# A change to a kernel

A Trainium2 kernel in Tile for eight cores. Each change is traced through the code before it is run; then its result is given, and at the end why.

## The inputs

From the reference program:

~~~python
kernel_name = 'mk_recurrent_d1_jaxref_r4_7fe1a6'
~~~

The reference program's inputs, by name, type and shape, before any split over the cores:

~~~text
L0_attn_u: bfloat16 [8, 1024, 256]
L0_attn_in_proj_w: bfloat16 [1156, 256]
L0_attn_conv_w: bfloat16 [640, 4]
L0_attn_conv_b: bfloat16 [640]
L0_attn_dt_bias: bfloat16 [4]
L0_attn_A_log: bfloat16 [4]
L0_attn_D: bfloat16 [4]
L0_attn_rms_w: bfloat16 [512]
L0_attn_out_w: bfloat16 [256, 512]
L0_ffn_gate_w: bfloat16 [16, 256]
L0_ffn_w_gate: bfloat16 [16, 256, 128]
L0_ffn_w_up: bfloat16 [16, 256, 128]
L0_ffn_w_down: bfloat16 [16, 128, 256]
L0_ffn_ws_gate: bfloat16 [256, 128]
L0_ffn_ws_up: bfloat16 [256, 128]
L0_ffn_ws_down: bfloat16 [128, 256]
~~~

## The kernel

This version passes the check below.

~~~python
from contextlib import ExitStack
import concourse.bass as bass
import concourse.tile as tile
from concourse import mybir
from concourse.libnrt import (
    PhysicalAddress,
    get_dma_mask_from_physical,
    logical_to_physical_core_id,
)
AF = mybir.ActivationFunctionType
OP = mybir.AluOpType
BF = mybir.dt.bfloat16
F32 = mybir.dt.float32
I32 = mybir.dt.int32
U32 = mybir.dt.uint32
AX = mybir.AxisListType
ET = mybir.EngineType
L = 1024
H = 256
NH = 4
E = 16
CUT = 5
CAPS = (128, 80)
NS = [E * n for n in CAPS]
PIECES = [(0, 2), (2, 4), (4, 6), (6, 8)]
def input_shard_spec():
    return {"L0_attn_u": (("core_a", "core_b", "hbm"), None, None)}
def kernel(tc, ins, outs):
    nc = tc.nc
    out = outs[0]
    u = ins["L0_attn_u"]
    V, S, G, T = nc.vector, nc.scalar, nc.gpsimd, nc.tensor
    order = mybir.DependencyInfo(mybir.DependencyClass.NoSync, mybir.DependencyReason.DATA)
    def after(inst, dep):
        tc.add_manual_dep(inst.ins, dep.ins.name, order, reason="engine order")
    with (
        tc.tile_pool(name="const", bufs=1) as cp,
        tc.tile_pool(name="work", bufs=2) as wp,
        tc.tile_pool(name="xp", bufs=3) as xp,
        tc.tile_pool(name="rp", bufs=1) as rp,
        tc.tile_pool(name="yp", bufs=3) as yp4,
        tc.tile_pool(name="ps", bufs=6, space=bass.MemoryType.PSUM) as pp,
        tc.tile_pool(name="pst", bufs=2, space=bass.MemoryType.PSUM) as pt,
        tc.manual_schedule(),
    ):
        def mm():
            return pp.tile([128, 512], F32, name="mm")
        def tpb():
            return pt.tile([128, 1024], BF, name="tpb")
        def shared_slot(name, n):
            return rp.tile([128, n], BF, name=name)[:]
        wi = ins["L0_attn_in_proj_w"]
        x = cp.tile([128, 8, H], BF, name="x")
        small = cp.tile([20, H], BF, name="small")
        cw = cp.tile([128, 5, 4], BF, name="cw")
        hv = cp.tile([128, 3, NH], BF, name="hv")
        winp = shared_slot("r4b", 2304).rearrange("p (e h) -> p e h", h=H)
        cbT = cp.tile([128, 5], BF, name="cbT")
        ow = cp.tile([128, 2, 512], BF, name="ow")
        rmsw = cp.tile([128, 4], BF, name="rmsw")
        W = cp.tile([128, E + 1, 3, 256], BF, name="W")
        xs = [nc.dram_tensor(f"xs{i}", [NS[i], H], BF) for i in range(2)]
        eo = [nc.dram_tensor(f"eo{i}", [NS[i], H], BF) for i in range(2)]
        Lm = cp.tile([128, 8, NH, 128], BF, name="Lm")
        zz = cp.tile([128, H], BF, name="zz")
        ones = cp.tile([128, 128], BF, name="ones")
        V.memset(ones[:], 1.0)
        V.memset(zz[:].bitcast(U32), 0)
        for c in range(0, 8, 2):
            (nc.sync, nc.scalar)[c // 2 % 2].dma_start(
                out=x[:, c : c + 2, :],
                in_=u[0, c * 128 : (c + 2) * 128, :].rearrange("(c p) h -> p c h", p=128),
            )
        nc.scalar.dma_start(out=cw[:], in_=ins["L0_attn_conv_w"][:, :].rearrange("(e p) k -> p e k", p=128))
        nc.sync.dma_start(out=small[0:16, :], in_=ins["L0_ffn_gate_w"][:, :])
        nc.sync.dma_start(out=small[16:20, :], in_=wi[1152:1156, :])
        nc.sync.dma_start(out=winp[:, 4:9, :], in_=wi[512:1152, :].rearrange("(e p) h -> p e h", p=128))
        for i, nm in enumerate(("dt_bias", "A_log")):
            nc.sync.dma_start(out=hv[:, i, :], in_=ins["L0_attn_" + nm][:].partition_broadcast(128))
        nc.sync.dma_start(out=winp[:, 0:4, :], in_=wi[0:512, :].rearrange("(e p) h -> p e h", p=128))
        for i in range(2):
            nc.sync.dma_start(out=xs[i][:, :].rearrange("(p b) h -> p b h", p=128), in_=zz[:, None, :].broadcast_to([128, NS[i] // 128, H]))
        nc.sync.dma_start(out=hv[:, 2, :], in_=ins["L0_attn_D"][:].partition_broadcast(128))
        nc.sync.dma_start(out=cbT[:], in_=ins["L0_attn_conv_b"][:].rearrange("(e p) -> p e", p=128))
        for i, sh in enumerate(("gate", "up")):
            nc.sync.dma_start(out=W[:, E, i], in_=ins["L0_ffn_ws_" + sh][:, :].rearrange("(p k) m -> p (k m)", k=2))
            nc.sync.dma_start(out=W[:, 0:E, i], in_=ins["L0_ffn_w_" + sh][:].rearrange("e (p k) m -> p e (k m)", k=2))
        nc.sync.dma_start(out=rmsw[:], in_=ins["L0_attn_rms_w"][:].rearrange("(c p) -> p c", p=128))
        nc.sync.dma_start(out=ow[:], in_=ins["L0_attn_out_w"][:, :].rearrange("(o p) c -> p o c", p=128))
        ident = cp.tile([128, 128], BF, name="ident")
        tri = cp.tile([128, 128], BF, name="tri")
        ustr = cp.tile([128, 128], BF, name="ustr")
        slt = cp.tile([128, 128], BF, name="slt")
        zb = cp.tile([128, 128], BF, name="zb")
        hm = cp.tile([128, 8], F32, name="hm")
        eps5 = cp.tile([128, 1], F32, name="eps5")
        V.memset(eps5[:], 1e-5)
        V.memset(zb[:], 0.0)
        LT = cp.tile([128, 4, 128], BF, name="LT")
        rhsL = cp.tile([128, 2, 8, 128], BF, name="rhsL")
        Csp = cp.tile([128, 4, 2, 4, 8], BF, name="Csp")
        pj = shared_slot("pj", 5 * (L + 3)).rearrange("p (e i) -> p e i", e=5)
        CT0 = cp.tile([128, L], BF, name="CT0")
        BwZ, Ss = [], []
        for i in range(2):
            BwZ.append(cp.tile([128, NH, 128], BF, name=f"BwZ{i}"))
        for i in range(7):
            Ss.append(cp.tile([128, NH, 128], BF, name=f"S{i}"))
        V.memset(Csp[:], 0.0)
        V.memset(LT[0:32], 1.0)
        V.memset(pj[:, :, 0:3], 0.0)
        V.memset(hm[:], -0.5)
        capc = cp.tile([1, 2], F32, name="capc")
        for i in range(2):
            V.memset(capc[:, i : i + 1], CAPS[i] + 0.5)
        V.memset(CT0[64:128, :], 0.0)
        for i in range(2):
            V.memset(BwZ[i][:, :, 0:64], 0.0)
        ioe = cp.tile([128, E], F32, name="ioe")
        off1 = cp.tile([128, 8, E], F32, name="off1")
        base1 = cp.tile([1, 8, E], BF, name="base1")
        G.affine_select(out=ident[:], in_=ones[:], pattern=[[-1, 128]], compare_op=OP.is_equal, fill=0.0, base=0, channel_multiplier=1)
        G.affine_select(out=slt[:], in_=ones[:], pattern=[[1, 128]], compare_op=OP.is_gt, fill=0.0, base=0, channel_multiplier=-1)
        G.iota(ioe[:], pattern=[[1, E]], base=0, channel_multiplier=0, allow_small_or_imprecise_dtypes=True)
        for n, cs in zip(CAPS, (slice(0, CUT), slice(CUT, 8))):
            G.iota(off1[:, cs], pattern=[[0, cs.stop - cs.start], [n, E]], base=n, channel_multiplier=0, allow_small_or_imprecise_dtypes=True)
            G.iota(base1[:, cs], pattern=[[0, cs.stop - cs.start], [n, E]], base=0, channel_multiplier=0, allow_small_or_imprecise_dtypes=True)
        G.affine_select(out=tri[:], in_=ones[:], pattern=[[1, 128]], compare_op=OP.is_ge, fill=0.0, base=0, channel_multiplier=-1)
        G.affine_select(out=ustr[:], in_=ones[:], pattern=[[-1, 128]], compare_op=OP.is_gt, fill=0.0, base=0, channel_multiplier=1)
        sel3 = cp.tile([64, 3, 8], F32, name="sel3")
        for r in (0, 32):
            G.affine_select(out=sel3[r : r + 32], in_=ones[r : r + 32, 0:24].rearrange("p (k a) -> p k a", k=3), pattern=[[-8, 3], [-1, 8]], compare_op=OP.is_equal, fill=0.0, base=0, channel_multiplier=1)
        sel = cp.tile([64, 8], BF, name="sel")
        G.tensor_tensor(out=sel3[:, 0], in0=sel3[:, 0], in1=sel3[:, 1], op=OP.add)
        G.tensor_tensor(out=sel[:], in0=sel3[:, 0], in1=sel3[:, 2], op=OP.add)
        selb = cp.tile([64, 8, 128], BF, name="selb")
        G.tensor_copy(out=selb[:], in_=sel[:, :, None].broadcast_to([64, 8, 128]))
        mA = cp.tile([64, 128], BF, name="mA")
        mB = cp.tile([64, 128], BF, name="mB")
        A2 = cp.tile([64, 128], BF, name="A2")
        G.affine_select(out=A2[:], in_=ones[0:64, :], pattern=[[1, 128]], compare_op=OP.is_ge, fill=0.0, base=0, channel_multiplier=-2)
        G.affine_select(out=mA[:], in_=A2[:], pattern=[[-1, 128]], compare_op=OP.is_ge, fill=0.0, base=1, channel_multiplier=2)
        G.affine_select(out=mB[:], in_=zb[0:64, :], pattern=[[1, 128]], compare_op=OP.is_ge, fill=-32768.0, base=0, channel_multiplier=-2)
        G.tensor_copy(out=LT[64:128], in_=mA[:, None, :].broadcast_to([64, 4, 128]))
        for i in range(2):
            G.tensor_copy(out=rhsL[64:128, i], in_=mB[:, None, :].broadcast_to([64, 8, 128]))
        dg = cp.tile([128, 20, 128], BF, name="dg")
        DI = cp.tile([128, NH, 128], BF, name="DI")
        st = cp.tile([128, 8, 6], F32, name="st")
        mv = cp.tile([128, 8, 2], F32, name="mv")
        rstd = cp.tile([128, 8], F32, name="rstd")
        nmean = cp.tile([128, 8], F32, name="nmean")
        xT = shared_slot("r4", 2048).rearrange("p (a b) -> p a b", a=2)
        xn = shared_slot("r4c", 2048).rearrange("p (c h) -> p c h", h=H)
        xnT = cp.tile([128, 2, L], BF, name="xnT")
        WT = cp.tile([128, 2, 1152], BF, name="WT")
        gdT = cp.tile([128, 2, 20], BF, name="gdT")
        for c in range(9):
            if c < 8:
                V.bn_stats(out=st[:, c, :], in_=x[:, c, :])
            if c > 0:
                V.bn_aggr(out=mv[:, c - 1, :], in_=st[:, c - 1, :])
        V.tensor_scalar(out=nmean[:], in0=mv[:, :, 0], scalar1=-1.0, scalar2=None, op0=OP.mult)
        S.activation(rstd[:, 0:1], eps5[:], AF.Sqrt)
        def transpose_tokens(src, dst, q, copy):
            ps = tpb()
            for hh in range(2):
                for c in range(4):
                    T.transpose(ps[:, (hh * 4 + c) * 128 : (hh * 4 + c + 1) * 128], src[:, q * 4 + c, hh::2], ident[:])
            copy(out=dst[:, :, q * 512 : (q + 1) * 512], in_=ps[:].rearrange("p (a b) -> p a b", a=2))
        transpose_tokens(x, xT, 0, S.copy)
        ps = tpb()
        for hh in range(2):
            T.transpose(ps[:, hh * 20 : hh * 20 + 20], small[:, hh::2], ident[0:20, 0:20])
        S.copy(out=gdT[:], in_=ps[:, 0:40].rearrange("p (a b) -> p a b", a=2))
        S.activation(rstd[:], mv[:, :, 1], AF.Sqrt, bias=eps5[:])
        transpose_tokens(x, xT, 1, S.copy)
        V.reciprocal(out=rstd[:], in_=rstd[:])
        for c in (0, 5, 1, 6, 2, 7, 3, 4):
            (V if c < 5 else G).tensor_scalar(out=xn[:, c, :], in0=x[:, c, :], scalar1=nmean[:, c : c + 1], scalar2=rstd[:, c : c + 1], op0=OP.add, op1=OP.mult)
        def weights(e0, ne, copy):
            ps = tpb()
            for hh in range(2):
                for e in range(ne):
                    T.transpose(ps[:, (hh * ne + e) * 128 : (hh * ne + e + 1) * 128], winp[:, e0 + e, hh::2], ident[:])
            copy(out=WT[:, :, e0 * 128 : (e0 + ne) * 128], in_=ps[:, 0 : 256 * ne].rearrange("p (a b) -> p a b", a=2))
        G.affine_select(out=dg[:], in_=cw[:].rearrange("p e k -> p (e k)")[:, :, None].broadcast_to([128, 20, 128]), pattern=[[0, 20], [-1, 128]], compare_op=OP.is_equal, fill=0.0, base=0, channel_multiplier=1)
        G.affine_select(out=DI[:], in_=hv[:, 2, :, None].broadcast_to([128, NH, 128]), pattern=[[0, NH], [-1, 128]], compare_op=OP.is_equal, fill=0.0, base=0, channel_multiplier=1)
        weights(7, 2, S.copy)
        sgps = mm()
        for hh in range(2):
            T.matmul(sgps[:, 0:16], lhsT=ones[:], rhs=gdT[:, hh, 0:16], start=(hh == 0), stop=(hh == 1))
        lps = mm()
        for c in range(8):
            for hh in range(2):
                T.matmul(lps[:, c * E : (c + 1) * E], lhsT=xT[:, hh, c * 128 : (c + 1) * 128], rhs=gdT[:, hh, 0:16], start=(hh == 0), stop=(hh == 1))
        lg = cp.tile([128, 8, E], F32, name="lg")
        V.tensor_tensor(out=lg[:], in0=sgps[:, None, 0:16].broadcast_to([128, 8, E]), in1=nmean[:, :, None].broadcast_to([128, 8, E]), op=OP.mult)
        V.tensor_tensor(out=lg[:], in0=lg[:], in1=lps[:, 0:128].rearrange("p (c e) -> p c e", c=8), op=OP.add)
        mx = cp.tile([128, 8, 8], F32, name="mx")
        ix = cp.tile([128, 8, 8], U32, name="ix")
        for c in range(8):
            V.max(out=mx[:, c, :], in_=lg[:, c, :])
        for c in range(8):
            V.max_index(out=ix[:, c, :], in_max=mx[:, c, :], in_values=lg[:, c, :])
        ixf = cp.tile([128, 8, 2], F32, name="ixf")
        V.tensor_copy(out=ixf[:], in_=ix[:, :, 0:2])
        oh = cp.tile([128, 2, 8, E], BF, name="oh")
        for k in range(2):
            V.tensor_tensor(out=oh[:, k], in0=ioe[:, None, :].broadcast_to([128, 8, E]), in1=ixf[:, :, k : k + 1].broadcast_to([128, 8, E]), op=OP.is_equal)
        ohf = cp.tile([128, 2, 8, E], F32, name="ohf")
        msk = cp.tile([128, 8, E], BF, name="msk")
        V.tensor_tensor(out=msk[:], in0=oh[:, 0], in1=oh[:, 1], op=OP.add)
        transpose_tokens(xn, xnT, 0, S.copy)
        transpose_tokens(xn, xnT, 1, S.copy)
        weights(4, 3, S.copy)
        dps = mm()
        for c in range(8):
            for hh in range(2):
                T.matmul(dps[:, c * NH : (c + 1) * NH], lhsT=xnT[:, hh, c * 128 : (c + 1) * 128], rhs=gdT[:, hh, 16:20], start=(hh == 0), stop=(hh == 1))
        dtr = cp.tile([128, 8, NH], F32, name="dtr")
        V.tensor_tensor(out=dtr[:], in0=dps[:, 0:32].rearrange("p (c h) -> p c h", c=8), in1=hv[:, None, 0, :].broadcast_to([128, 8, NH]), op=OP.add)
        sg = cp.tile([128, 8, 2], F32, name="sg")
        V.tensor_tensor(out=sg[:], in0=mx[:, :, 0:2], in1=rstd[:, :, None].broadcast_to([128, 8, 2]), op=OP.mult)
        V.tensor_scalar(out=sg[:], in0=sg[:], scalar1=-87.0, scalar2=None, op0=OP.max)
        def in_proj(e, q, copy):
            ps = mm()
            for hh in range(2):
                T.matmul(ps[:], lhsT=WT[:, hh, 512 + e * 128 : 640 + e * 128], rhs=xnT[:, hh, q * 512 : (q + 1) * 512], start=(hh == 0), stop=(hh == 1))
            copy(out=pj[:, e, 3 + q * 512 : 3 + (q + 1) * 512], in_=ps[:])
        rps = mm()
        nps = mm()
        def rank_matmuls():
            T.matmul(rps[:, 0:128], lhsT=slt[:], rhs=msk[:].rearrange("p c e -> p (c e)"), start=True, stop=False, skip_group_check=True)
            T.matmul(rps[:, 0:128], lhsT=ones[0:1, :], rhs=base1[:].rearrange("p c e -> p (c e)"), start=False, stop=False, skip_group_check=True)
            for c in range(7):
                end = CUT if c < CUT else 8
                if c + 1 < end:
                    T.matmul(rps[:, (c + 1) * E : end * E].rearrange("p (c e) -> p c e", e=E), lhsT=ones[:], rhs=msk[:, c, None, :].broadcast_to([128, end - 1 - c, E]), start=False, stop=(c == 6), skip_group_check=True)
            for q, cs in enumerate((range(CUT), range(CUT, 8))):
                for c in cs:
                    T.matmul(nps[:, q * E : (q + 1) * E], lhsT=ones[:], rhs=msk[:, c, :], start=(c == cs[0]), stop=(c == cs[-1]))
        rank_matmuls()
        S.activation(dtr[:], dtr[:], AF.Softplus)
        ea = cp.tile([128, NH], F32, name="ea")
        S.activation(ea[:], hv[:, 1, :], AF.Exp)
        S.activation(sg[:], sg[:], AF.Exp, scale=-1.0)
        in_proj(4, 0, S.copy)
        rk = cp.tile([128, 8, E], F32, name="rk")
        rkp = rps[:, 0:128].rearrange("p (c e) -> p c e", c=8)
        V.tensor_tensor(out=rk[:], in0=rkp, in1=off1[:], op=OP.is_ge)
        V.scalar_tensor_tensor(out=rk[:], in0=rk[:], scalar=8192.0, in1=rkp, op0=OP.mult, op1=OP.add)
        rk2 = cp.tile([128, 2, 8, E], F32, name="rk2")
        V.tensor_tensor(out=rk2[:], in0=oh[:], in1=rk[:, None].broadcast_to([128, 2, 8, E]), op=OP.mult)
        posf = cp.tile([128, 2, 8], F32, name="posf")
        V.reduce_sum(out=posf[:], in_=rk2[:], axis=AX.X)
        pos = cp.tile([128, 2, 8], I32, name="pos")
        V.tensor_copy(out=pos[:], in_=posf[:])
        for i in range(2):
            V.tensor_scalar(out=rhsL[32:64, i], in0=selb[32:64], scalar1=-1.0, scalar2=None, op0=OP.mult)
        dta = cp.tile([128, 8, NH], F32, name="dta")
        V.tensor_tensor(out=dta[:], in0=dtr[:], in1=ea[:, None, :].broadcast_to([128, 8, NH]), op=OP.mult)
        V.tensor_scalar(out=dta[:], in0=dta[:], scalar1=-1.0, scalar2=-87.0, op0=OP.mult, op1=OP.max)
        dap = cp.tile([128, 2, 32], BF, name="dap")
        V.tensor_copy(out=dap[:, 0], in_=dta[:].rearrange("p c h -> p (c h)"))
        V.tensor_tensor(out=dap[:, 1], in0=dta[:].rearrange("p c h -> p (c h)"), in1=dap[:, 0], op=OP.subtract)
        for c in range(8):
            for k in range(2):
                i = G.indirect_dma_start(out=xs[int(c >= CUT)][:, :], out_offset=bass.IndirectOffsetOnAxis(ap=pos[:, k, c : c + 1], axis=0), in_=xn[:, c, :], in_offset=None, oob_is_err=False)
                if c not in (0, CUT) or k > 0:
                    tc.declare_no_dep(i.ins, group=f"sc{int(c >= CUT)}", reason="distinct rows")
                tc.add_to_no_dep_group(f"sc{int(c >= CUT)}", i.ins)
        in_proj(4, 1, S.copy)
        in_proj(0, 0, S.copy)
        cps = mm()
        for i, w in ((2, tri), (0, ustr), (1, ones)):
            for part in range(2):
                T.matmul(cps[:, i * 32 : (i + 1) * 32], lhsT=w[:], rhs=dap[:, part], start=(part == 0), stop=(part == 1))
        cum = cps[:, 64:96].rearrange("p (q a) -> p q a", q=4)
        r1 = cp.tile([128, 4, 8], F32, name="r1")
        V.tensor_copy(out=Csp[:, :, :, 0, :], in_=cum[:, :, None, :].broadcast_to([128, 4, 2, 8]))
        V.tensor_tensor(out=r1[:], in0=cum, in1=Csp[:, :, 0, 0, :], op=OP.subtract)
        V.tensor_copy(out=Csp[:, :, :, 1, :], in_=r1[:, :, None, :].broadcast_to([128, 4, 2, 8]))
        V.tensor_tensor(out=Csp[:, :, :, 2, :], in0=r1[:, :, None, :].broadcast_to([128, 4, 2, 8]), in1=Csp[:, :, :, 1, :], op=OP.subtract)
        V.tensor_copy(out=ohf[:], in_=oh[:])
        top = cp.tile([1, 2], F32, name="top")
        V.reduce_max(out=top[:], in_=nps[0:1, 0 : 2 * E].rearrange("p (q e) -> p q e", q=2), axis=AX.X)
        V.tensor_tensor(out=top[:], in0=top[:], in1=capc[:], op=OP.is_gt)
        over = cp.tile([1, 1], I32, name="over")
        V.reduce_max(out=over[:], in_=top[:], axis=AX.X)
        posg = cp.tile([128, 2, 8], I32, name="posg")
        V.tensor_copy(out=posg[:], in_=pos[:])
        in_proj(1, 0, S.copy)
        dec = cp.tile([128, 2, 8, NH], F32, name="dec")
        ec16 = cp.tile([128, 32], BF, name="ec16")
        S.activation(ec16[:], cps[:, 64:96], AF.Exp)
        S.activation(dec[:].rearrange("p a c h -> p (a c h)"), cps[:, 0:64], AF.Exp)
        wz = []
        weights(0, 4, lambda out, in_: wz.append((out, in_)))
        in_proj(2, 0, S.copy)
        ps = tpb()
        T.transpose(ps[0:32, 512:640], ec16[:], ident[:])
        for q in range(4):
            T.transpose(ps[0:64, q * 128 : (q + 1) * 128], Csp[:, q].rearrange("p d k a -> p (d k a)"), ident[:])
        segT = cp.tile([32, 512], BF, name="segT")
        V.tensor_copy(out=segT[:], in_=ps[0:32, 0:512])
        S.copy(out=LT[32:64].rearrange("p q i -> p (q i)"), in_=ps[32:64, 0:512])
        def seg_mask(q, a=0, b=8):
            V.tensor_tensor(out=rhsL[0:32, q % 2, a:b], in0=selb[0:32, a:b], in1=segT[:, None, q * 128 : (q + 1) * 128].broadcast_to([32, b - a, 128]), op=OP.mult)
        seg_mask(0, 0, 4)
        seg_mask(0, 4, 8)
        seg_mask(1)
        ecT = cp.tile([32, 128], BF, name="ecT")
        S.copy(out=ecT[:], in_=ps[0:32, 512:640])
        ecd = nc.dram_tensor("ecd", [32, 128], BF)
        nc.sync.dma_start(out=ecd[:, :], in_=ecT[:])
        nc.sync.dma_start(out=W[:, E, 2], in_=ins["L0_ffn_ws_down"][:, :])
        nc.sync.dma_start(out=W[:, 0:E, 2], in_=ins["L0_ffn_w_down"][:].rearrange("e p h -> p e h"))
        ecb = cp.tile([128, 8, NH, 128], BF, name="ecb")
        in_proj(3, 0, S.copy)
        for c in range(8):
            ps = mm()
            T.matmul(ps[:], lhsT=LT[:, c // 2, :], rhs=rhsL[:, c // 2 % 2, (c % 2) * 4 : (c % 2) * 4 + 4, :].rearrange("p a i -> p (a i)"), start=True, stop=True)
            S.activation(Lm[:, c].rearrange("p h i -> p (h i)"), ps[:], AF.Exp)
            if c in (1, 3):
                seg_mask(c // 2 + 2)
            if c % 2:
                in_proj(c // 2, 1, V.tensor_copy)
        NG = 8
        xbs, xts, ams = {}, {}, {}
        def ex_load(g):
            n = CAPS[g // 4]
            xbs[g] = xp.tile([128, 4, H], BF, name="xb")
            r = g % 4 * 4 * n
            nc.sync.dma_start(out=xbs[g][0:n], in_=xs[g // 4][r : r + 4 * n, :].rearrange("(b p) h -> p b h", p=n))
        for g in range(3):
            ex_load(g)
        nc.sync.dma_start(out=ecb[:].rearrange("p c h i -> p (c h i)"), in_=ecd[:, :].flatten().partition_broadcast(128))
        ye = cp.tile([128, 4096], BF, name="ye")[:].rearrange("p (c k h) -> p c k h", c=8, k=2)
        Wf = W[:].rearrange("p e w m -> p (e w m)")
        some = nc.values_load(over[0:1, 0:1], min_val=0, max_val=1, skip_runtime_bounds_check_because="a comparison")
        with tc.If(some > 0):
            V.memset(ye[:], 0.0)
            with tc.For_i(0, E) as e:
                for q in range(2):
                    gu = (mm(), mm())
                    for w in range(2):
                        for hh in range(2):
                            T.matmul(gu[w][:], lhsT=Wf[:, bass.ds(e * 768 + (w * 256 + hh * 128), 128)], rhs=xnT[:, hh, q * 512 : (q + 1) * 512], start=(hh == 0), stop=(hh == 1))
                    a = wp.tile([128, 512], BF, name="a")
                    S.activation(a[:], gu[0][:], AF.Silu)
                    V.tensor_tensor(out=a[:], in0=a[:], in1=gu[1][:], op=OP.mult)
                    for c in range(q * 4, q * 4 + 4):
                        o = mm()
                        T.matmul(o[:, 0:H], lhsT=a[:, c % 4 * 128 : (c % 4 + 1) * 128], rhs=Wf[:, bass.ds(e * 768 + 512, 256)], start=True, stop=True)
                        for k in range(2):
                            V.scalar_tensor_tensor(out=ye[:, c, k, :], in0=o[:, 0:H], scalar=ohf[:, k, c, bass.ds(e, 1)], in1=ye[:, c, k, :], op0=OP.mult, op1=OP.add)
            V.memset(posg[:], 16384)
        V.tensor_scalar(out=sg[:], in0=sg[:], scalar1=1.0, scalar2=None, op0=OP.add)
        V.reciprocal(out=sg[:], in_=sg[:])
        ssum = cp.tile([128, 8], F32, name="ssum")
        V.tensor_tensor(out=ssum[:], in0=sg[:, :, 0], in1=sg[:, :, 1], op=OP.add)
        V.tensor_scalar(out=ssum[:], in0=ssum[:], scalar1=1e-20, scalar2=None, op0=OP.add)
        V.reciprocal(out=ssum[:], in_=ssum[:])
        rw = cp.tile([128, 8, 2], F32, name="rw")
        V.tensor_tensor(out=rw[:], in0=sg[:], in1=ssum[:, :, None].broadcast_to([128, 8, 2]), op=OP.mult)
        V.tensor_scalar(out=rw[:], in0=rw[:], scalar1=2.5, scalar2=None, op0=OP.mult)
        xc = cp.tile([128, 5, L], BF, name="xc")
        ash = cp.tile([128, L], BF, name="ash")
        def conv(e, q):
            ps = mm()
            for k in range(4):
                T.matmul(ps[:], lhsT=dg[:, e * 4 + k, :], rhs=pj[:, e, q * 512 + k : q * 512 + k + 512], start=(k == 0), stop=(k == 3))
            S.activation(xc[:, e, q * 512 : (q + 1) * 512], ps[:], AF.Silu, bias=cbT[:, e : e + 1])
        def zproj(h, q):
            sl = slice(q * 512, (q + 1) * 512)
            ps = mm()
            for hh in range(2):
                T.matmul(ps[:], lhsT=WT[:, hh, h * 128 : (h + 1) * 128], rhs=xnT[:, hh, sl], start=(hh == 0), stop=(hh == 1))
            S.activation(zy[0][:, h, sl], ps[:], AF.Tanh, scale=0.5)
        def shared(q):
            sl = slice(q * 512, (q + 1) * 512)
            gu = (mm(), mm())
            for w in range(2):
                for hh in range(2):
                    T.matmul(gu[w][:], lhsT=W[:, E, w, hh * 128 : (hh + 1) * 128], rhs=xnT[:, hh, sl], start=(hh == 0), stop=(hh == 1))
            a = wp.tile([128, 512], BF, name="a")
            S.activation(a[:], gu[0][:], AF.Silu)
            V.tensor_tensor(out=ash[:, sl], in0=a[:], in1=gu[1][:], op=OP.mult)
        XB = cp.tile([128, 8, 5, 128], BF, name="XB")
        rr = cp.tile([128, 8], F32, name="rr")
        owT = cp.tile([128, 4, H], BF, name="owT")
        CBs = cp.tile([128, 8, 128], BF, name="CBs")
        def cb_stage(q):
            ps = mm()
            for c in range(4):
                sl = slice((q * 4 + c) * 128, (q * 4 + c + 1) * 128)
                T.matmul(ps[:, c * 128 : (c + 1) * 128], lhsT=xc[:, 4, sl], rhs=CT0[:, sl], start=True, stop=True)
            V.tensor_tensor(out=CBs[:, q * 4 : q * 4 + 4, :], in0=ps[:].rearrange("p (c i) -> p c i", c=4), in1=tri[:, None, :].broadcast_to([128, 4, 128]), op=OP.mult)
        def mix_m(c, eng):
            eng.tensor_tensor(out=Lm[:, c], in0=Lm[:, c], in1=CBs[:, c, None, :].broadcast_to([128, NH, 128]), op=OP.mult)
        def mix(c):
            sl = slice(c * 128, (c + 1) * 128)
            G.tensor_tensor(out=Lm[:, c], in0=Lm[:, c], in1=DI[:], op=OP.add)
            if c > 0:
                G.tensor_tensor(out=ecb[:, c], in0=ecb[:, c], in1=xc[:, 4, None, sl].broadcast_to([128, NH, 128]), op=OP.mult)
        def state_a(c):
            sl = slice(c * 128, (c + 1) * 128)
            ps = tpb()
            for e in (4, 0, 1, 2, 3):
                T.transpose(ps[:, e * 128 : (e + 1) * 128], xc[:, e, sl], ident[:])
            S.copy(out=XB[:, c].rearrange("p a b -> p (a b)"), in_=ps[:, 0:640])
            if c < 7:
                V.tensor_tensor(out=BwZ[c % 2][:, :, 64:128], in0=XB[:, c, 4, None, 0:64].broadcast_to([128, NH, 64]), in1=dec[:, 0, c, :, None].broadcast_to([128, NH, 64]), op=OP.mult)
        def state_b(c):
            if c < 7:
                sp = mm()
                for h in range(NH):
                    T.matmul(sp[:, h * 128 : (h + 1) * 128], lhsT=BwZ[c % 2][:, h, :], rhs=XB[:, c, h, :], start=True, stop=True)
                if c == 0:
                    V.tensor_copy(out=Ss[c][:].rearrange("p a b -> p (a b)"), in_=sp[:])
                else:
                    for h in range(NH):
                        V.scalar_tensor_tensor(out=Ss[c][:, h, :], in0=Ss[c - 1][:, h, :], scalar=dec[:, 1, c, h : h + 1], in1=sp[:, h * 128 : (h + 1) * 128], op0=OP.mult, op1=OP.add)
        def output_y(c, mid=None):
            yp = mm()
            for h in range(NH):
                o = yp[:, h * 128 : (h + 1) * 128]
                T.matmul(o, lhsT=XB[:, c, h, :], rhs=Lm[:, c, h, :], start=True, stop=(c == 0))
                if c > 0:
                    T.matmul(o, lhsT=Ss[c - 1][:, h, :], rhs=ecb[:, c, h, :], start=False, stop=True)
            yg = yp4.tile([128, NH, 128], BF, name="yg")
            y2 = yp4.tile([128, NH, 128], BF, name="y2")
            if c >= 4:
                S.activation(y2[:].rearrange("p h i -> p (h i)"), yp[:], AF.Square)
            if mid is not None:
                mid(y2)
            V.scalar_tensor_tensor(out=yg[:], in0=zy[0][:, :, c * 128 : (c + 1) * 128], scalar=1.0, in1=yp[:].rearrange("p (h i) -> p h i", h=NH), op0=OP.add, op1=OP.mult)
            if c < 4:
                S.activation(y2[:].rearrange("p h i -> p (h i)"), yp[:], AF.Square)
            return yg, y2
        def squares(a, b, ps, k, y2s):
            for c in range(a, b):
                for h in range(NH):
                    T.matmul(ps[:, k + c - a : k + c - a + 1], lhsT=y2s[c - a][:, h, :], rhs=ones[:, 0:1], start=(h == 0), stop=(h == 3))
        def mean(a, b, ps, k):
            V.tensor_scalar(out=rr[:, a:b], in0=ps[:, k : k + b - a], scalar1=4.0 / 512, scalar2=4e-5, op0=OP.mult, op1=OP.add)
        def output_s(c, yg, y2):
            so = mm()
            if c < 4:
                squares(c, c + 1, so, H, [y2])
            for h in range(NH):
                T.matmul(so[:, 0:H], lhsT=yg[:, h, :], rhs=owT[:, h, :], start=(h == 0), stop=(h == 3))
            if c < 4:
                mean(c, c + 1, so, H)
            S.copy(out=s_all[:, c, :], in_=so[:, 0:H])
        def rms(a, b):
            G.tensor_tensor(out=rr[:, a:b], in0=rr[:, a:b], in1=hm[:, a:b], op=OP.pow)
        def ex_transpose(g):
            n = CAPS[g // 4]
            tp = tpb()
            for hh in range(2):
                for b in range(4):
                    T.transpose(tp[:, (hh * 4 + b) * n : (hh * 4 + b + 1) * n], xbs[g][0:n, b, hh::2], ident[0:n, 0:n])
            xts[g] = wp.tile([128, 1024], BF, name="xt")
            V.tensor_copy(out=xts[g][:, 0 : 8 * n], in_=tp[:, 0 : 8 * n])
        def ex_up(g):
            n = CAPS[g // 4]
            gu = (mm(), mm())
            for w in range(2):
                for j in range(4):
                    for hh in range(2):
                        T.matmul(gu[w][:, j * n : (j + 1) * n], lhsT=W[:, g % 4 * 4 + j, w, hh * 128 : (hh + 1) * 128], rhs=xts[g][:, (hh * 4 + j) * n : (hh * 4 + j + 1) * n], start=(hh == 0), stop=(hh == 1))
            a = wp.tile([128, 512], BF, name="a")
            S.activation(a[:, 0 : 4 * n], gu[0][:, 0 : 4 * n], AF.Silu)
            ams[g] = wp.tile([128, 512], BF, name="am")
            V.tensor_tensor(out=ams[g][:, 0 : 4 * n], in0=a[:, 0 : 4 * n], in1=gu[1][:, 0 : 4 * n], op=OP.mult)
        def ex_down(g, queue=None):
            n = CAPS[g // 4]
            eob = wp.tile([128, 4, H], BF, name="eob")
            for b in range(2):
                o = mm()
                for j in range(2):
                    jj = b * 2 + j
                    T.matmul(o[0:n, j * H : (j + 1) * H], lhsT=ams[g][:, jj * n : (jj + 1) * n], rhs=W[:, g % 4 * 4 + jj, 2, :], start=True, stop=True)
                (V.tensor_copy if g == 7 and b == 1 else S.copy)(out=eob[0:n, 2 * b : 2 * b + 2, :].rearrange("p a b -> p (a b)"), in_=o[0:n, :])
            r = g % 4 * 4 * n
            (queue or nc.sync).dma_start(out=eo[g // 4][r : r + 4 * n, :].rearrange("(b p) h -> p b h", p=n), in_=eob[0:n])
        zy = []
        dw = shared_slot("r4b", 2304)[:, 0:2048].rearrange("p (a i) -> p a i", i=128)
        s_all = shared_slot("r4c", 2048).rearrange("p (c h) -> p c h", h=H)
        mineall = shared_slot("r4", 2048).rearrange("p (c h) -> p c h", h=H)
        everys = [cp.tile([128, 7, (b - a) * H], BF, name=f"every{i}") for i, (a, b) in enumerate(PIECES)]
        def out_weights():
            ps = tpb()
            for ct in range(4):
                for o in range(2):
                    T.transpose(ps[:, (ct * 2 + o) * 128 : (ct * 2 + o + 1) * 128], ow[:, o, ct * 128 : (ct + 1) * 128], ident[:])
            V.tensor_tensor(out=owT[:], in0=ps[:].rearrange("p (a b) -> p a b", a=4), in1=rmsw[:, :, None].broadcast_to([128, 4, H]), op=OP.mult)
        def gather(c):
            for k in range(2):
                G.indirect_dma_start(out=ye[:, c, k, :], out_offset=None, in_=eo[int(c >= CUT)][:, :], in_offset=bass.IndirectOffsetOnAxis(ap=posg[:, k, c : c + 1], axis=0), oob_is_err=False)
        def combine(c):
            f = mm()
            T.matmul(f[:, 0:H], lhsT=ash[:, c * 128 : (c + 1) * 128], rhs=W[:, E, 2, :], start=True, stop=False)
            T.matmul(f[:, 0:H], lhsT=dw[:, 2 * c, :], rhs=ye[:, c, 0, :], start=False, stop=False)
            T.matmul(f[:, 0:H], lhsT=dw[:, 2 * c + 1, :], rhs=ye[:, c, 1, :], start=False, stop=True)
            gg = wp.tile([128, H], BF, name=f"gg{c % 2}")
            S.activation(gg[:], f[:, 0:H], AF.Silu)
            V.scalar_tensor_tensor(out=gg[:], in0=gg[:], scalar=rr[:, c : c + 1], in1=s_all[:, c, :], op0=OP.mult, op1=OP.mult)
            V.tensor_tensor(out=mineall[:, c, :], in0=gg[:], in1=x[:, c, :], op=OP.add)
        def send(i):
            a, b = PIECES[i]
            every = everys[i]
            mine = mineall[:, a:b, :]
            for arm in tc.SwitchCoreId([ET.Pool, ET.SP], n=128):
                lg0 = arm.logical
                base = lg0 - lg0 % 8
                phys = [logical_to_physical_core_id(base + r, arm.node_id_4, trn_type="TRN2") for r in range(8)]
                masks = [get_dma_mask_from_physical(phys[r], phys[0]) for r in range(8)]
                if lg0 % 8 == 0:
                    if i == 0:
                        cc.wait_entry_barrier(synchronizes=[p[:] for p in everys])
                    cc.wait_inc(cc.sems[i], sum(bin(m).count("1") for m in masks[1:]), acquire=[every[:]])
                    nc.sync.dma_start(out=out[0, a * 128 : b * 128, :].rearrange("(c p) h -> p c h", p=128), in_=mine)
                    for c in range(a, b):
                        nc.sync.dma_start(out=out[1:8, c * 128 : (c + 1) * 128, :].rearrange("r p h -> p r h"), in_=every[:, :, (c - a) * H : (c - a + 1) * H])
                else:
                    pa = PhysicalAddress.from_phys(phys[0])
                    cc.remote_dma(every[:, lg0 % 8 - 1, :], mine.rearrange("p c h -> p (c h)"), remote_sem=cc.sems[i], pid=pa.pnc, routing_id=pa.rid, dma_engine_mask=masks[lg0 % 8])
        G.affine_select(out=dw, in_=rw[:].rearrange("p c k -> p (c k)")[:, :, None].broadcast_to([128, 16, 128]), pattern=[[0, 16], [-1, 128]], compare_op=OP.is_equal, fill=0.0, base=0, channel_multiplier=1)
        for q in range(2):
            conv(4, q)
            V.tensor_copy(out=CT0[0:64, q * 512 : (q + 1) * 512], in_=xc[64:128, 4, q * 512 : (q + 1) * 512])
        S.copy(out=wz[0][0][:, 0], in_=wz[0][1][:, 0])
        conv(0, 0)
        S.copy(out=wz[0][0][:, 1], in_=wz[0][1][:, 1])
        shared(0)
        conv(1, 0)
        ex_transpose(0)
        conv(2, 0)
        cb_stage(0)
        conv(3, 0)
        ex_transpose(1)
        ex_up(0)
        cb_stage(1)
        for c in range(4):
            mix_m(c, G)
            mix(c)
        state_a(0)
        mix_m(4, V)
        mix(4)
        cc = None
        yy = {}
        def ys(c):
            if c < 8:
                yy[c] = output_y(c)
            if c > 0:
                output_s(c - 1, *yy.pop(c - 1))
        def new_z():
            zy.append(shared_slot("pj", 5 * (L + 3))[:, 0 : NH * L].rearrange("p (h i) -> p h i", h=NH))
        fill = {
            0: [lambda: conv(0, 1), lambda: conv(1, 1)],
            1: [lambda: conv(2, 1), lambda: conv(3, 1)],
            2: [lambda: (new_z(), zproj(0, 0)), lambda: zproj(1, 0)],
            3: [out_weights, lambda: (zproj(2, 0), zproj(3, 0))],
            4: [lambda: ys(0), lambda: zproj(0, 1)],
            5: [lambda: ys(1), lambda: zproj(1, 1), lambda: ys(2), lambda: zproj(2, 1)],
            6: [lambda: ys(3), lambda: output_s(3, *yy.pop(3))],
        }
        stack = ExitStack()
        with stack:
            for g in range(NG):
                if g + 1 < NG:
                    ex_up(g + 1)
                if g + 3 < NG:
                    ex_load(g + 3)
                if g < 7:
                    state_a(g + 1)
                ex_down(g)
                fill[g][0]()
                if g + 2 < NG:
                    ex_transpose(g + 2)
                if g == 6:
                    zproj(3, 1)
                    ex_down(7, nc.scalar)
                    fill[g][1]()
                    state_b(g)
                    combine(0)
                    combine(1)
                    break
                state_b(g)
                for f in fill[g][1:]:
                    f()
                if g in (0, 1, 2):
                    mix_m(g + 5, V)
                    mix(g + 5)
                if g == 3:
                    cc = stack.enter_context(tc.collective(replica_groups=[list(range(8))], shared_outs=[p[:] for p in everys], sems=len(PIECES)))
                    for c in range(CUT):
                        gather(c)
                if g == 5:
                    rms(0, 2)
            rms(2, 4)
            yy[4] = output_y(4)
            gather(5)
            send(0)
            yy[5] = output_y(5)
            sq = mm()
            squares(4, 6, sq, 0, [yy[4][1], yy[5][1]])
            mean(4, 6, sq, 0)
            rms(4, 6)
            gather(6)
            combine(2)
            combine(3)
            send(1)
            shared(1)
            yy[6] = output_y(6)
            output_s(4, *yy[4])
            output_s(5, *yy[5])
            combine(4)
            combine(5)
            gather(7)
            send(2)
            def mid(y2):
                sq = mm()
                squares(6, 8, sq, 0, [yy[6][1], y2])
                mean(6, 8, sq, 0)
            yy[7] = output_y(7, mid)
            rms(6, 8)
            output_s(6, *yy[6])
            output_s(7, *yy[7])
            combine(6)
            combine(7)
            send(3)
~~~

## The check

Each version is built for the chip and then run in the instruction-level simulator with its race detector on. The run must end, and the outputs must be finite and agree with the reference within bounds. A version can fail by a data race, a semaphore race, a deadlock, NaN or inf, wrong values, a read of memory that it has not written, or a refusal by the build. The simulator fills memory that was never written with NaN and refuses most reads of bytes that still belong to an earlier tile. Tile gives a tile its slot at its first write; tiles of one tag take their slots in the order in which the code first writes them, while other ready work may be reordered; a deadlock over slots is found when the kernel is built.

## Change 1, to the kernel above

~~~diff
--- before.py
+++ after.py
@@ -308,34 +308,10 @@
         def seg_mask(q, a=0, b=8):
             V.tensor_tensor(out=rhsL[0:32, q % 2, a:b], in0=selb[0:32, a:b], in1=segT[:, None, q * 128 : (q + 1) * 128].broadcast_to([32, b - a, 128]), op=OP.mult)
         seg_mask(0, 0, 4)
-        seg_mask(0, 4, 8)
-        seg_mask(1)
-        ecT = cp.tile([32, 128], BF, name="ecT")
-        S.copy(out=ecT[:], in_=ps[0:32, 512:640])
-        ecd = nc.dram_tensor("ecd", [32, 128], BF)
-        nc.sync.dma_start(out=ecd[:, :], in_=ecT[:])
         nc.sync.dma_start(out=W[:, E, 2], in_=ins["L0_ffn_ws_down"][:, :])
         nc.sync.dma_start(out=W[:, 0:E, 2], in_=ins["L0_ffn_w_down"][:].rearrange("e p h -> p e h"))
-        ecb = cp.tile([128, 8, NH, 128], BF, name="ecb")
-        in_proj(3, 0, S.copy)
-        for c in range(8):
-            ps = mm()
-            T.matmul(ps[:], lhsT=LT[:, c // 2, :], rhs=rhsL[:, c // 2 % 2, (c % 2) * 4 : (c % 2) * 4 + 4, :].rearrange("p a i -> p (a i)"), start=True, stop=True)
-            S.activation(Lm[:, c].rearrange("p h i -> p (h i)"), ps[:], AF.Exp)
-            if c in (1, 3):
-                seg_mask(c // 2 + 2)
-            if c % 2:
-                in_proj(c // 2, 1, V.tensor_copy)
-        NG = 8
-        xbs, xts, ams = {}, {}, {}
-        def ex_load(g):
-            n = CAPS[g // 4]
-            xbs[g] = xp.tile([128, 4, H], BF, name="xb")
-            r = g % 4 * 4 * n
-            nc.sync.dma_start(out=xbs[g][0:n], in_=xs[g // 4][r : r + 4 * n, :].rearrange("(b p) h -> p b h", p=n))
-        for g in range(3):
-            ex_load(g)
-        nc.sync.dma_start(out=ecb[:].rearrange("p c h i -> p (c h i)"), in_=ecd[:, :].flatten().partition_broadcast(128))
+        held = []
+        in_proj(3, 0, lambda out, in_: held.append((out, in_)))
         ye = cp.tile([128, 4096], BF, name="ye")[:].rearrange("p (c k h) -> p c k h", c=8, k=2)
         Wf = W[:].rearrange("p e w m -> p (e w m)")
         some = nc.values_load(over[0:1, 0:1], min_val=0, max_val=1, skip_runtime_bounds_check_because="a comparison")
@@ -356,6 +332,33 @@
                         for k in range(2):
                             V.scalar_tensor_tensor(out=ye[:, c, k, :], in0=o[:, 0:H], scalar=ohf[:, k, c, bass.ds(e, 1)], in1=ye[:, c, k, :], op0=OP.mult, op1=OP.add)
             V.memset(posg[:], 16384)
+            S.activation(capc[:], capc[:], AF.Exp, scale=0.0)
+        seg_mask(0, 4, 8)
+        seg_mask(1)
+        ecT = cp.tile([32, 128], BF, name="ecT")
+        S.copy(out=ecT[:], in_=ps[0:32, 512:640])
+        ecd = nc.dram_tensor("ecd", [32, 128], BF)
+        nc.sync.dma_start(out=ecd[:, :], in_=ecT[:])
+        ecb = cp.tile([128, 8, NH, 128], BF, name="ecb")
+        S.copy(out=held[0][0], in_=held[0][1])
+        for c in range(8):
+            ps = mm()
+            T.matmul(ps[:], lhsT=LT[:, c // 2, :], rhs=rhsL[:, c // 2 % 2, (c % 2) * 4 : (c % 2) * 4 + 4, :].rearrange("p a i -> p (a i)"), start=True, stop=True)
+            S.activation(Lm[:, c].rearrange("p h i -> p (h i)"), ps[:], AF.Exp)
+            if c in (1, 3):
+                seg_mask(c // 2 + 2)
+            if c % 2:
+                in_proj(c // 2, 1, V.tensor_copy)
+        NG = 8
+        xbs, xts, ams = {}, {}, {}
+        def ex_load(g):
+            n = CAPS[g // 4]
+            xbs[g] = xp.tile([128, 4, H], BF, name="xb")
+            r = g % 4 * 4 * n
+            nc.sync.dma_start(out=xbs[g][0:n], in_=xs[g // 4][r : r + 4 * n, :].rearrange("(b p) h -> p b h", p=n))
+        for g in range(3):
+            ex_load(g)
+        nc.sync.dma_start(out=ecb[:].rearrange("p c h i -> p (c h i)"), in_=ecd[:, :].flatten().partition_broadcast(128))
         V.tensor_scalar(out=sg[:], in0=sg[:], scalar1=1.0, scalar2=None, op0=OP.add)
         V.reciprocal(out=sg[:], in_=sg[:])
         ssum = cp.tile([128, 8], F32, name="ssum")
~~~

### Trace

1. Hunks.
 - Hunk 1 leaves `seg_mask(0, 0, 4)` and the two `W[..., 2]` loads ahead of the `tc.If`. `in_proj(3, 0)` now defers its evacuation into `held`. The rest (`seg_mask(0, 4, 8)`, `seg_mask(1)`, `ecT`, `ecd`, `ecb`, the eight-trip `Lm` loop, `ex_load`) leaves this place.
 - Hunk 2 adds `S.activation(capc[:], capc[:], AF.Exp, scale=0.0)` at the end of the If body. After the If it puts back the removed lines in their old order, with `S.copy(out=held[0][0], in_=held[0][1])` where `in_proj(3, 0, S.copy)` stood.
 - Touched: PSUM tags `mm` (6 slots) and `tpb` (2 slots), and `pj`, `rhsL`, `capc`, `ecd`, `W`.

2. Names. Does `ps` in `S.copy(out=ecT[:], in_=ps[0:32, 512:640])` still name the tile with the transposed `ec16`? The If body binds `gu`, `a`, `o`, `e`, `q`, `w`, `hh`, `c` and `k`. `in_proj` has its own local `ps`. The top-level `ps = mm()` comes only in the later `Lm` loop. So `ps` is still the `tpb` tile that `T.transpose(ps[0:32, 512:640], ec16[:], ident[:])` wrote. Rebinding `a` does no harm, because `seg_mask` has its own parameter `a`.

3. `tpb` slots. `weights(0, 4, ...)` holds one until the two `wz` copies. The Csp/ec16 tile holds the other until the `ecT` copy. The If body calls no `tpb()`, and neither does the moved code. The next one is `ex_transpose(0)`, after `ecT` and both `wz` copies in code order. Two slots suffice.

4. `mm` slots. `in_proj(3, 0)` now keeps one bank across the If. Earlier readers: `rps` ends at `scalar_tensor_tensor` on `rk`, `nps` at `reduce_max`, `cps` at the `dec` activation and the `r1`/Csp reads, and the other projections at their copies. All of these precede the If, so five banks can become free.
 One loop trip makes, for q=0, gu0, gu1 and four `o`, then the same for q=1: twelve tiles. gu0 and gu1 end at the Silu and the multiply. Each `o` ends after its two `scalar_tensor_tensor` reads.
 First trip: gu takes two, and the `o` tiles use the rest and recycle. Trip 8 and trip 15 behave alike. At most two tiles must coexist for progress, and none of the body's releases depends on the held copy. Slots come from a free pool, so the held bank need not be the next one given out.

5. After the If. On ScalarE the order is the `ecT` copy, the held copy, then the Exps. The held copy waits only for the two matmuls of `in_proj(3, 0)`, which were issued before the If. The `Lm` loop then has its sixth bank back. Its c=0 matmul reads `rhsL[:, 0, 0:4]` and c=1 reads `[:, 0, 4:8]`, both masked by then; c=2 and 3 read half 1. `seg_mask(2)` at c=1 and `seg_mask(3)` at c=3 rewrite a half after its readers, with tracked order. No cycle appears.

6. Does the fallback path still have its inputs? It reads `Wf` at `e * 768 + 512`, the down weights. Both down loads still stand before the If. `xnT`, `ohf`, `over` and `posg` are also produced earlier. Nothing moved below the If is read in it.

7. Values crossing a branch. The held PSUM tile is written before the If and read after it. The `wz` tile already has that shape in the kernel. `segT`, `LT` and `pj` cross likewise as SBUF tiles, and dependencies are tracked by tile access.

8. New activation. `capc` is [1, 2] fp32, filled by `V.memset` for both columns. exp(0 · 128.5) = 1, finite. Its earlier reader is the `is_gt`, a tracked write-after-read against VectorE; nothing reads `capc` later. In and out are SBUF and start at partition 0. ScalarE accepts an immediate scale. On table sets, the Trainium skill's "ScalarE: Activation LUTs" says that a pass puts a load before each activation that needs one, so Silu before Exp gives no stale table on either path.

9. Moved DMAs. `ecd` is written from `ecT`, then read by the broadcast into `ecb`, in the old order; `mix` reads `ecb` later. `ex_load(0..2)` still follows the scatters into `xs`, and `ex_transpose(0)` still follows the loads. `pj[:, 3, 3:515]` is filled before `conv(3, 0)`. No tile is added, so space is unchanged.

10. Forecast. The riskiest new access is the held `mm` tile read after the If. It is closed by the five remaining banks and by `S.copy(out=held[0][0], ...)` standing before the next `mm()`. No fault was found; a pass is expected.

Verdict before the run: it passes the check (chance of passing: 88 in 100).

### Result

The version deadlocked.

~~~text
concourse.bass_interp.DeadlockException: Deadlock detected!
Tile mm_563 (needed by I-549, BassTileConditionalBlock from kernel.py::318) is waiting for a slot of tag 'mm' (without tag= or offset=, a tile's tag is its name) of pool 'ps' (bufs=6); only 1 of that tag's slots is held (by mm_538), but this control-flow block can't start until as many are free as its body uses.
If the tiles on a line above must be live at the same time, raise bufs= for their tag or give some of them another tag.
Core 0, ins I-615, InstTensorTensor from kernel.py::309 deadlocked waiting for instruction I-549, BassTileConditionalBlock from kernel.py::318 to start in instruction I-615
Core 0, ins I-616, InstTensorTensor from kernel.py::309 deadlocked waiting for instruction I-615, InstTensorTensor from kernel.py::309 to start in instruction I-616
Core 0, ins I-618, InstTensorCopy from kernel.py::339 deadlocked waiting for instruction I-549, BassTileConditionalBlock from kernel.py::318 to start in instruction I-618
Core 0, ins I-619, InstDMACopy from kernel.py::341 deadlocked waiting for instruction I-618, InstTensorCopy from kernel.py::339 to complete in instruction I-619
Core 0, ins I-619, InstDMACopy from kernel.py::341 deadlocked waiting for instruction I-549, BassTileConditionalBlock from kernel.py::318 to start in instruction I-619
Core 0, ins I-621, InstTensorCopy from kernel.py::343 deadlocked waiting for instruction I-618, InstTensorCopy from kernel.py::339 to start in instruction I-621
Core 0, ins I-623, InstMatmult from kernel.py::346 deadlocked waiting for instruction I-610, InstMatmult from kernel.py::331 to start in instruction I-623
Core 0, ins I-623, InstMatmult from kernel.py::346 deadlocked waiting for instruction I-549, BassTileConditionalBlock from kernel.py::318 to start in instruction I-623
Core 0, ins I-624, InstActivation from kernel.py::347 deadlocked waiting for instruction I-623, InstMatmult from kernel.py::346 to complete in instruction I-624
[cut]
~~~

## Trying a fix

The message says that the `tc.If` block, I-549, cannot start: it needs slots of tag `mm`, of which `ps` has six, and the single held one, `mm_538`, is one too many. The body makes 12 `mm()` tiles per loop trip (two halves of 2 + 4), so it likely claims all six slots, and they must be free before the block starts. `mm_538` is the tile of `in_proj(3, 0, lambda ...)`; its only reader, I-621, is the held `S.copy`, now below the block. I-621 waits behind I-618, which waits for I-549: a cycle. Step 4 counted slots inside the body, not at its entry. A repair must evacuate this tile before the If; raising `bufs` would exceed the eight PSUM banks. The held `tpb` tiles are harmless, since the body uses no `tpb`. The printed message is cut.

~~~diff
--- before.py
+++ after.py
@@ -311,6 +311,5 @@
         nc.sync.dma_start(out=W[:, E, 2], in_=ins["L0_ffn_ws_down"][:, :])
         nc.sync.dma_start(out=W[:, 0:E, 2], in_=ins["L0_ffn_w_down"][:].rearrange("e p h -> p e h"))
-        held = []
-        in_proj(3, 0, lambda out, in_: held.append((out, in_)))
+        in_proj(3, 0, S.copy)
         ye = cp.tile([128, 4096], BF, name="ye")[:].rearrange("p (c k h) -> p c k h", c=8, k=2)
         Wf = W[:].rearrange("p e w m -> p (e w m)")
@@ -341,5 +340,4 @@
         nc.sync.dma_start(out=ecd[:, :], in_=ecT[:])
         ecb = cp.tile([128, 8, NH, 128], BF, name="ecb")
-        S.copy(out=held[0][0], in_=held[0][1])
         for c in range(8):
             ps = mm()
~~~

With `S.copy` before the If, every `mm` tile made above it has its last reader above it, so all six slots can be free at entry. `pj` is filled earlier than in the failing version, and no tile is added. What remains is the moved mask, `ecd` and `ex_load` code, plus the `capc` activation in the body; their inputs are tracked and survive the block. A second fault hidden by the deadlock is possible but unlikely. Chance of passing: 90 in 100.

The patched version passed the check.

The run confirms that copying the tile out before the If ends the deadlock. One held slot of six kept the block from starting and none held let it start, so the body claims all six. The patched version was not run on a chip. The patch cures the fault. It gives up only the deferral of this copy. "A repair must evacuate this tile before the If" is too strong: the whole projection could instead stand after the If, before `conv(3, 0)` reads `pj`.

## Why change 1 failed

The deciding rule comes from the message: a control-flow block "can't start until as many are free as its body uses". It is admitted as a unit, and under this kernel's `tc.manual_schedule()` the held `S.copy` written after it stays behind it, so that release cannot supply a slot for its start, whatever its body could recycle once running. Before the change, `in_proj(3, 0, S.copy)` emptied its bank above the If, and no `mm` tile spanned the block.

On a chip. The build stops while the instructions are being ordered, so no program exists and nothing reaches a chip.

The trace in hindsight. Step 4 went wrong. It counted twelve tiles correctly, then took "At most two tiles must coexist for progress" as enough, and from the true "Slots come from a free pool" assumed that the block could start with five slots and recycle them inside.

Step 5's "The held copy waits only for the two matmuls" is false, since the copy also stands behind the block. Its "No cycle appears" is false for the same reason.

Step 7 took the `wz` tile as a precedent, but that is tag `tpb`, which the body never uses; the passing kernel holds no `mm` tile across the If.

Step 10's "closed by the five remaining banks" is false, and its "standing before the next `mm()`" looks only below the block and overlooks the body's own calls, `gu = (mm(), mm())` and `o = mm()`. Setting these against `bufs=6` and the late release would have shown the risk before the run. The other moved code and the `capc` activation remain in the patched version, which passed.

To carry over. When a change keeps a pool tile that the body does not use live across a `tc.If`, count the slots of that same tag that the body's new tiles use and check that this many are free; under `tc.manual_schedule()`, as here, do not count on any release that stands after the block. Do not count on the body to get by with fewer through recycling: this body recycles slots for its twelve tiles, and five free slots did not let it start.
